# A change to a kernel

A Trainium2 kernel in Tile. Each change is traced through the code before it is run; then its result is given, and at the end why.

## The inputs

The reference program's inputs, by name, type and shape:

~~~text
x: float32 [8, 256, 1024]
ctx_4096: float32 [8, 256, 1024]
L0_attn_w_qkv: float32 [1024, 1536]
L0_attn_w_o: float32 [1024, 1024]
L0_xattn_Wq: float32 [1024, 1024]
L0_xattn_bq: float32 [1024]
L0_xattn_Wk: float32 [1024, 1024]
L0_xattn_bk: float32 [1024]
L0_ffn_qweight: int32 [8, 1024, 32]
L0_ffn_lut4: float32 [1024, 16]
L0_ffn_lut8: float32 [1024, 256]
L0_ffn_bias: float32 [1024]
~~~

## The kernel

This version passes the check below. Parts that the changes do not touch are left out, as marked.

~~~python
from contextlib import ExitStack
import concourse.bass as bass
import concourse.tile as tile
from concourse import mybir
from concourse.bass import ts
from concourse.masks import make_identity
from concourse._compat import with_exitstack
F32 = mybir.dt.float32
BF16 = mybir.dt.bfloat16
I32 = mybir.dt.int32
AF = mybir.ActivationFunctionType
ALU = mybir.AluOpType
AX = mybir.AxisListType
PSUM = bass.MemoryType.PSUM
P = 128
B, S, D = 8, 256, 1024
NT = B * S // P
KC = D // P
NST = S // P
HD = 32
NKV = 8
EPS = 1e-5
EST_T = 64.0
NEG = -3.0e38
ROPE_THETA = 10000.0
def run(steps):
    for _ in steps:
        pass
class InOrder:
    def __init__(self, tc, engine):
        self.tc, self.engine = tc, engine
    def __getattr__(self, name):
        issue = getattr(self.engine, name)
        return lambda *args, **kw: self.tc.keep_in_program_order(issue(*args, **kw))
@with_exitstack
def decoder_layer(
# ... lines 37 to 41 left out
    c_t: bass.AP,
    w_q: bass.AP,
    w_kv: bass.AP,
    w_o: bass.AP,
    wq: bass.AP,
# ... lines 47 to 57 left out
):
    nc = tc.nc
    const = ctx.enter_context(tc.tile_pool(name="const", bufs=1))
    small = ctx.enter_context(tc.tile_pool(name="small", bufs=4))
    dram = ctx.enter_context(tc.tile_pool(name="dram", bufs=1, space=bass.MemoryType.DRAM))
    p_tp = ctx.enter_context(tc.tile_pool(name="p_tp", bufs=2, space=PSUM))
    pe, dve, act, pool_e = (InOrder(tc, e) for e in (nc.tensor, nc.vector, nc.scalar, nc.gpsimd))
    matmul, transpose = pe.matmul, pe.transpose
    sync = InOrder(tc, nc.sync)
    def bank(pool, tag, bufs=None):
        return pool.tile([P, 512], F32, tag=tag, name=tag, bufs=bufs)
    ident = const.tile([P, P], F32, name="ident")
    make_identity(nc, ident)
    eps = const.tile([P, 1], F32, name="eps")
    dve.memset(eps, EPS)
    ones = const.tile([P, 1], F32, name="ones")
    dve.memset(ones, 1.0)
    causal = const.tile([P, S], F32, name="causal")
# ... lines 76 to 85 left out
    bqk = const.tile([P, 1], F32, name="bqk")
    wkq = const.tile([P, KC], F32, name="wkq")
    norms = const.tile([P, NT], F32, name="norms")
    mv1 = const.tile([P, NT, 2], F32, name="mv1")
    rs1 = const.tile([P, NT], F32, name="rs1")
    m_d = dram.tile([KC, P, D + 2], F32, name="m_d")
    wr_d = dram.tile([KC, P, D], F32, name="wr_d")
    wf_d = dram.tile([2, 2, P, 4, 512], F32, name="wf_d")
    u_d = dram.tile([D], F32, name="u_d")
    q_d = [dram.tile([2, P, 4, S], F32, name=f"q_d{b}") for b in range(B)]
    k_d = [dram.tile([P, 2, S], F32, name=f"k_d{b}") for b in range(B)]
    v_d = [dram.tile([P, NST, NKV * HD], F32, name=f"v_d{b}") for b in range(B)]
    h1_d = [dram.tile([P, D], F32, name=f"h1_d{t}") for t in range(NT)]
    h2_d = [dram.tile([P, D], F32, name=f"h2_d{t}") for t in range(NT)]
    def left_side(eng, a11, a12, a21, a22, s1, s2, s3, s4):
        sums = [
            lambda: eng.tensor_tensor(s1, a21, a22, ALU.add),
            lambda: eng.tensor_tensor(s2, s1, a11, ALU.subtract),
            lambda: eng.tensor_tensor(s3, a11, a21, ALU.subtract),
            lambda: eng.tensor_tensor(s4, a12, s2, ALU.subtract),
        ]
        return [None, a11, a12, s4, a22, s1, s2, s3], sums
    def right_side(eng, b11, b12, b21, b22, t1, t2, t3, t4):
        sums = [
            lambda: eng.tensor_tensor(t1, b12, b11, ALU.subtract),
            lambda: eng.tensor_tensor(t2, b22, t1, ALU.subtract),
            lambda: eng.tensor_tensor(t3, b22, b12, ALU.subtract),
            lambda: eng.tensor_tensor(t4, b21, t2, ALU.subtract),
        ]
        return [None, b11, b21, b22, t4, t1, t2, t3], sums
    def make(sums, n=4):
        for _ in range(min(n, len(sums))):
            sums.pop(0)()
    def classical(pool, a, w, n, put):
        banks = {}
        for j, k in ((0, 0), (0, 1), (1, 0), (1, 1)):
            for i in range(2):
                if k == 0:
                    banks[i] = bank(pool, "xz"[i])
                for q in range(4):
                    matmul(
                        banks[i][:, :n],
                        lhsT=a[i][k][:, q, :],
                        rhs=w[k][j][:, q, :],
                        start=k == 0 and q == 0,
                        stop=k == 1 and q == 3,
                    )
                    if q == 1:
                        yield
                if k:
                    put(i, j, banks[i])
                yield
    def winograd(pool, product, put, add, xbufs=None):
        xb = bank(pool, "x", xbufs)
        yield from product(1, xb, True)
        put(0, 0, xb)
        yield
        zb = bank(pool, "z")
        yield from product(2, zb, True)
        add(0, 0, zb)
        yield
        yield from product(6, xb, False)
        put(0, 1, xb)
        yield
        zb = bank(pool, "z")
        yield from product(5, zb, True)
        put(1, 1, zb)
        yield
        yield from product(7, xb, False)
        add(1, 1, xb)
        yield
        yield from product(3, zb, False)
        add(0, 1, zb)
        yield
        yield from product(4, xb, False)
        put(1, 0, xb)
        yield
    def token_rows(a, w, n=512):
        def product(i, ps, start):
            for k in range(4):
                matmul(
                    ps[:, :n],
                    lhsT=a[i][:, k, :],
                    rhs=w[i][:, k, :],
                    start=start and k == 0,
                    stop=k == 3,
                    skip_group_check=not start,
                )
                if k == 1:
                    yield
        return product
    def weight_rows(w, t):
        def product(i, ps, start):
            for d in range(4):
                if d == 2:
                    yield
                for k in range(4):
                    matmul(
                        ps[:, ts(d, P)],
                        lhsT=w[i][:, k, ts(d, P)],
                        rhs=t[i][:, k, :],
                        start=start and d == 0 and k == 0,
                        stop=k == 3,
                        skip_group_check=True,
                    )
        return product
    def quads(pool, src, tag, width=512):
        t = [pool.tile([P, 4, width], F32, name=f"{tag}{i}", tag=f"{tag}{i}") for i in range(7)]
        for i in (0, 2, 1, 3):
            sync.dma_start(t[i], src[i // 2, i % 2])
        return t
    def right_quads(eng, pool, src, tag, width=512):
        b11, b12, b21, b22, t1, t2, t4 = quads(pool, src, tag, width)
        return right_side(eng, b11, b12, b21, b22, t1, t2, b12, t4)
    def token_sides(side, pool, tag, t, bufs=1):
        s = pool.tile([P, 3, 4, P], F32, tag=tag, name=tag, bufs=bufs)
        low, high = slice(0, 4), slice(4, 8)
        sums = (s[:, 0], s[:, 1], t[:, 1, low], s[:, 2])
        if side is left_side:
            return side(pool_e, t[:, 0, low], t[:, 0, high], t[:, 1, low], t[:, 1, high], *sums)
        return side(pool_e, t[:, 0, low], t[:, 1, low], t[:, 0, high], t[:, 1, high], *sums)
    def transpose_rows(dst, srcs):
        for i, half in ((i, half) for i in range(len(srcs)) for half in range(2)):
            ps = bank(p_tp, "tp")
            for q in range(4):
                transpose(ps[:, ts(q, P)], srcs[i][:, ts(4 * half + q, P)], ident)
            to = dst[:, i, 4 * half : 4 * half + 4, :].rearrange("p k s -> p (k s)")
            (dve.tensor_copy if half else act.copy)(to, ps)
    def moments(t, mv):
        st = small.tile([P, 2, 6], F32, tag="st", name="st")
        for half in range(2):
            dve.bn_stats(st[:, half, :], t[:, ts(half, 512)])
        dve.bn_aggr(mv, st.rearrange("p a b -> p (a b)"))
    def deviations(mv):
        sd = small.tile([P, NT], F32, tag="sd", name="sd")[:, : mv.shape[1]]
        act.activation(sd, mv[:, :, 1], AF.Sqrt, bias=eps)
        return sd
    def normed(t, mv, rs):
        dve.tensor_scalar(t, t, mv[:, 0:1], rs, op0=ALU.subtract, op1=ALU.mult)
    def layernorm(t):
        mv = small.tile([P, 1, 2], F32, tag="mv", name="mv")
        moments(t, mv[:, 0])
        rs = small.tile([P, 1], F32, tag="rs", name="rs")
        dve.reciprocal(rs, deviations(mv))
        normed(t, mv[:, 0], rs)
    def dequant(pool, bits, planes, lut, width, bufs):
        leaves = 1 << (planes - 1)
        words = width // 32
        for oi in range(KC):
            qw = pool.tile([P, planes, D // 32], I32, tag="qw", name="qw", bufs=bufs)
            nc.sync.dma_start(qw, qweight[:planes, ts(oi, P), :].rearrange("b o w -> o b w"))
            lt = pool.tile([P, leaves, 2], F32, tag="lt", name="lt", bufs=bufs)
            nc.sync.dma_start(lt, lut[ts(oi, P), :].rearrange("o (k two) -> o k two", two=2))
            for i in range(0, D, width):
                m = pool.tile([P, planes, words, 32], I32, tag="m", name="m")
                dve.tensor_tensor(
                    m,
                    qw[:, :, i // 32 : i // 32 + words, None].to_broadcast([P, planes, words, 32]),
                    bits[:, None, None, :].to_broadcast([P, planes, words, 32]),
                    ALU.bitwise_and,
                )
                m3 = m.rearrange("p b w s -> p b (w s)")
                yield
                t = pool.tile([P, leaves, width], F32, tag="t", name="t", bufs=bufs)
                act.copy(t, lt[:, :, 0:1].to_broadcast([P, leaves, width]))
                dve.copy_predicated(
                    t,
                    m3[:, 0:1, :].to_broadcast([P, leaves, width]),
                    lt[:, :, 1:2].to_broadcast([P, leaves, width]),
                )
                for lev in range(1, planes):
                    yield
                    step = 1 << lev
                    n = leaves // step
                    dve.copy_predicated(
                        t[:, 0::step, :],
                        m3[:, lev : lev + 1, :].to_broadcast([P, n, width]),
                        t[:, step // 2 :: step, :],
                    )
                nc.sync.dma_start(wr_d[oi, :, i : i + width], t[:, 0, :])
                yield
    def transpose_weights(pool, put):
        def load(oi):
            row = pool.tile([P, D], F32, tag="row", name="row", bufs=2)
            nc.sync.dma_start(row, wr_d[oi])
            return row
        ahead = load(0)
        for oi in range(KC):
            row = ahead
            if oi + 1 < KC:
                ahead = load(oi + 1)
            for half in range(2):
                tp = bank(p_tp, "tp")
                for q in range(4):
                    transpose(tp[:, ts(q, P)], row[:, ts(4 * half + q, P)], ident)
                put(oi, tp, half)
                yield
    m_stack = ExitStack()
    m_pool = m_stack.enter_context(tc.tile_pool(name="m", bufs=1))
    third = (D + 2) // 3
    def weight_product():
        bq_bc = m_pool.tile([P, D], F32, name="bq_bc")
        nc.sync.dma_start(bq_bc, bq.partition_broadcast(P))
        wide = dq.tile([P, D], F32, tag="row", name="wide", bufs=2)
        nc.sync.dma_start(wide, bk.partition_broadcast(P))
        dve.tensor_tensor_reduce(
            wide, wide, bq_bc, 1.0, 0.0, op0=ALU.mult, op1=ALU.add, accum_out=bqk
        )
        def load(n, i):
            if i == 0:
                wk_n = m_pool.tile([P, KC, third], F32, tag="wk", name="wk", bufs=2)
                sync.dma_start(wk_n, wk[n])
                wks.append(wk_n)
            wq_i = m_pool.tile([P, KC, P], F32, tag="wq", name="wq", bufs=2)
            sync.dma_start(wq_i, wq[i])
            return wq_i
# ... lines 302 to 304 left out
        for k, (n, i) in enumerate(pieces):
            yield
            wq_i, wk_n = loaded.pop(0), wks[n]
            ps = bank(m_banks[-1], "xz"[k % 2])[:, :third]
            for q in range(KC):
                matmul(
# ... lines 311 to 318 left out
            if k + 2 < len(pieces):
                loaded.append(load(*pieces[k + 2]))
            m = m_pool.tile([P, 512], F32, tag="m", name="m", bufs=2)[:, :third]
            act.copy(m, ps)
            nc.sync.dma_start(m_d[i, :, ts(n, third)], m)
            if n == 2:
                u = D - 2 * third
                nc.sync.dma_start(u_d[ts(i, P)].rearrange("(p o) -> p o", o=1), m[:, u : u + 1])
                wide = dq.tile([P, D], F32, tag="row", name="wide", bufs=2)
                nc.sync.dma_start(wide, wk_t[ts(i, P), :])
                dve.tensor_tensor_reduce(
                    wide, wide, bq_bc, 1.0, 0.0, op0=ALU.mult, op1=ALU.add,
                    accum_out=wkq[:, i : i + 1],
                )
    product = weight_product()
    m_banks = []
    def products(n):
        for _ in range(2 * n):
            next(product, None)
            yield
    dq = m_stack.enter_context(tc.tile_pool(name="dq", bufs=1))
    bits = dq.tile([P, 32], I32, name="bits")
    low = dequant(dq, bits, 4, lut4, 128, 2)
    def low_steps(n):
        for _ in range(n):
            next(low, None)
    def put_low(oi, tp, half):
        stage = m_pool.tile([P, 512], F32, tag="m", name="stage", bufs=2)
        act.copy(stage, tp)
        to = wf_d[half, oi // 4, :, :, ts(oi % 4, P)]
        nc.sync.dma_start(to, stage.rearrange("p (q o) -> p q o", q=4))
    low_turned = transpose_weights(dq, put_low)
    s1_stack = ExitStack()
    p1 = s1_stack.enter_context(tc.tile_pool(name="p1", bufs=2, space=PSUM))
    w_pool = s1_stack.enter_context(tc.tile_pool(name="wa", bufs=1, side="right"))
    f_pool = s1_stack.enter_context(tc.tile_pool(name="f", bufs=2, side="right"))
    def tokens_of(b):
        xt = f_pool.tile([P, NST, KC, P], F32, tag="xt", name="xt")
        for half in range(2):
            for st in range(NST):
                low_high = slice(4 * half, 4 * half + 4)
                nc.sync.dma_start(xt[:, st, low_high], x_t[b, :, st, low_high])
                if b == 0 and st == 0:
                    for q in range(4):
                        nc.sync.dma_start(raw_q[2 * half][:, q], w_q[half, 0, :, q])
        return xt
    raw_q = [w_pool.tile([P, 4, 512], F32, name=f"wq{i}") for i in range(7)]
    xt_0 = tokens_of(0)
    cs = f_pool.tile([P, NST, 48], F32, name="cs", bufs=1)
    nc.sync.dma_start(cs, rope.rearrange("(s p) a -> p s a", p=P))
    nc.sync.dma_start(raw_q[1], w_q[0, 1])
    nc.sync.dma_start(raw_q[3], w_q[1, 1])
    b11, b12, b21, b22, t1, t2, t4 = raw_q
    w1q, w1q_sums = right_side(dve, b11, b12, b21, b22, t1, t2, b12, t4)
    nc.sync.dma_start(bits, bit)
    def rotate(acc, st, jn, to):
        n = HD * 4 * jn
        pairs = acc[:, :n].rearrange("p (r j i two) -> p r j i two", r=4, j=jn, two=2)
        order = "p (j r i two) -> p r j i two" if jn == 4 else "p (r j i two) -> p r j i two"
        ra = f_pool.tile([P, 512], F32, tag="ra", name="ra", bufs=5)
        rb = f_pool.tile([P, 512], F32, tag="rb", name="rb")
        pa, pb = (t[:, :n].rearrange(order, r=4, j=jn, two=2) for t in (ra, rb))
        cos, nsin, sin = (
            cs[:, st : st + 1, None, ts(i, 16)].to_broadcast([P, 4, jn, 16]) for i in range(3)
        )
        dve.tensor_tensor(pa[..., 0], pairs[..., 0], cos, ALU.mult)
        dve.tensor_tensor(pa[..., 1], pairs[..., 1], cos, ALU.mult)
        dve.tensor_tensor(pb[..., 0], pairs[..., 1], nsin, ALU.mult)
        dve.tensor_tensor(pb[..., 1], pairs[..., 0], sin, ALU.mult)
        pool_e.tensor_tensor(ra[:, :n], ra[:, :n], rb[:, :n], ALU.add)
        def turn():
            tp = bank(p_tp, "tp")
            for j in range(jn):
                transpose(tp[:, ts(j, P)], ra[:, ts(j, P)], ident)
            tp = tp[:, :n].rearrange("p (j s) -> p j s", j=jn)
            act.mul(to, tp, 1.0 / HD**0.5 if jn == 4 else 1.0)
        later.append((step + 7, turn))
    later = []
    begun = {}
    def begin(b):
        begun[b] = token_sides(left_side, f_pool, "sx", tokens_of(b), 2)
    raw_kv = quads(w_pool, w_kv, "wkv", NKV * HD)
    c11, c12, c21, c22, t1, t2, t4 = raw_kv
    w1kv, w1kv_sums = right_side(pool_e, c11, c12, c21, c22, t1, t2, c12, t4)
    def front(b):
        n_kv = NKV * HD
        k_t = f_pool.tile([P, 2, S], F32, tag="k_t", name="k_t", bufs=1)
        v = f_pool.tile([P, NST, NKV * HD], F32, tag="v", name="v", bufs=1)
        q_t = [f_pool.tile([P, 4, S], F32, tag=f"q_t{jb}", name="q_t", bufs=1) for jb in range(2)]
        acc = {}
        def put_q(st, half, ps):
            acc[st, half] = f_pool.tile([P, 512], F32, tag="acc", name="acc", bufs=4)
            act.copy(acc[st, half], ps)
            if (st, half) == (1, 0):
                finish_q(st, half)
        def add_q(st, half, ps):
            dve.tensor_tensor(acc[st, half], ps, acc[st, half], ALU.add)
            finish_q(st, half)
        def finish_q(st, half):
            rotate(acc[st, half], st, 4, q_t[half][:, :, ts(st, P)])
        def put_kv(st, half, ps):
            n = NKV * HD
            if half:
                act.copy(v[:, st, :], ps[:, :n])
                return
            acc[st] = f_pool.tile([P, 512], F32, tag="acc", name="acc", bufs=4)
            act.copy(acc[st][:, :n], ps[:, :n])
            if st == 1:
                rotate(acc[st], st, 2, k_t[:, :, ts(st, P)])
        def add_kv(st, half, ps):
            n = NKV * HD
            to = v[:, st, :] if half else acc[st][:, :n]
            dve.tensor_tensor(to, ps[:, :n], to, ALU.add)
            if not half:
                rotate(acc[st], st, 2, k_t[:, :, ts(st, P)])
        def whole_q(st, half, ps):
            put_q(st, half, ps)
            if (st, half) != (1, 0):
                finish_q(st, half)
        def whole_kv(st, half, ps):
            put_kv(st, half, ps)
            if (st, half) == (0, 0):
                rotate(acc[0], 0, 2, k_t[:, :, :P])
        if b:
            a, _ = begun.pop(b)
            yield from winograd(p1, token_rows(a, w1q), put_q, add_q)
        else:
            a = [[xt_0[:, st, 4 * k : 4 * k + 4, :] for k in range(2)] for st in range(NST)]
            yield from classical(p1, a, (raw_q[0:2], raw_q[2:4]), 512, whole_q)
        def keep_q():
            for jb in range(2):
                nc.sync.dma_start(q_d[b][jb], q_t[jb])
        later.append((step + 7, keep_q))
        if b:
            yield from winograd(p1, token_rows(a, w1kv, n_kv), put_kv, add_kv)
        else:
            yield from classical(p1, a, (raw_kv[0:2], raw_kv[2:4]), n_kv, whole_kv)
        def keep_kv():
            nc.sync.dma_start(k_d[b], k_t)
            nc.sync.dma_start(v_d[b], v)
        later.append((step + 7, keep_kv))
    at = {(0, n): (w1q_sums, 1) for n in (18, 21, 24, 27)} | {
        (1, n): (w1kv_sums, 1) for n in (2, 6, 10, 14)
    }
    step, steps, low_done = 0, 32 + 28 * (B - 1), 0
    for b in range(B):
        for n, _ in enumerate(front(b), 1):
            step += 1
            while later and later[0][0] <= step:
                later.pop(0)[1]()
            while low_done * (steps - 20) < 225 * (step - 20):
                low_steps(1)
                low_done += 1
            make(*at.get((b, n), ([], 0)))
            if n == 12 and b + 1 < B:
                begin(b + 1)
            if n in ((16, 19, 22, 25) if b else (26, 28, 30, 32)) and b + 1 < B:
                make(begun[b + 1][1], 1)
            if step == 160:
                next(product)
    m_banks.append(p1)
    for _, f in later:
        next(product)
        f()
    s1_stack.close()
    w_pool = ctx.enter_context(tc.tile_pool(name="w", bufs=1, side="right"))
    o_stack = ExitStack()
    p2 = o_stack.enter_context(tc.tile_pool(name="p2", bufs=1, space=PSUM))
    o_pool = o_stack.enter_context(tc.tile_pool(name="o", bufs=2, side="right"))
    a_stack = ExitStack()
    a_pool = a_stack.enter_context(tc.tile_pool(name="a", bufs=2, side="right"))
    fetched = {}
    def fetch_qkv(b):
        k_t = a_pool.tile([P, 2, S], F32, tag="k_t", name="k_t")
        sync.dma_start(k_t, k_d[b])
        q_t = []
        for jb in range(2):
            t = a_pool.tile([P, 4, S], F32, tag="q_t", name="q_t", bufs=3)
            sync.dma_start(t, q_d[b][jb])
            q_t.append(t)
        v = a_pool.tile([P, NST, NKV * HD], F32, tag="v", name="v")
        sync.dma_start(v, v_d[b])
        fetched[b] = q_t, k_t, v
    m_banks.append(p2)
    fetch_qkv(0)
    run(products(2))
    w2, w2_sums = right_quads(pool_e, w_pool, w_o, "w")
    o_ts = {}
    class Visit:
        def __init__(self, b, jb, st, j0, nj):
            self.b, self.jb, self.st, self.j0, self.nj = b, jb, st, j0, nj
            self.nk = P * (st + 1)
            self.soft = []
        def scores(self):
            q_t, k_t, self.v = fetched[self.b]
            self.ps = p2.tile([P, 4, 512], F32, tag="sc", name="sc")
            for j in range(self.nj):
                for r in range(4):
                    rows = slice(HD * r, HD * r + HD)
                    matmul(
                        self.ps[:, r, j * self.nk : (j + 1) * self.nk],
# ... lines 520 to 524 left out
        def largest(self, half):
            n, nk = 2 * self.nj, self.nk
            pr = a_pool.tile([P, n, nk], F32, tag="pr", name="pr", bufs=5)
            dve.tensor_tensor(
                pr,
                self.ps[:, 2 * half : 2 * half + 2, :].rearrange("p r (j t) -> p (r j) t", t=nk),
                causal[:, None, S - nk :].to_broadcast([P, n, nk]),
                ALU.add,
            )
            nm = small.tile([P, n], F32, tag="nm", name="nm")
            dve.tensor_reduce(nm, pr, AX.X, ALU.max, negate=True)
            self.soft.append((pr, nm))
        def exponentials(self, half):
            pr, nm = self.soft[half]
            n = 2 * self.nj
            sums = small.tile([P, n], F32, tag="sums", name="sums")
            for i in range(n):
                act.activation(
                    pr[:, i, :],
                    pr[:, i, :],
                    AF.Exp,
                    bias=nm[:, i : i + 1],
                    accum_out=sums[:, i : i + 1],
                )
            self.soft[half] = pr, sums
        def normalise(self, half):
            pr, sums = self.soft[half]
            n, nk = 2 * self.nj, self.nk
            rsum = small.tile([P, n], F32, tag="rsum", name="rsum")
            dve.reciprocal(rsum, sums)
            pool_e.tensor_tensor(pr, pr, rsum[:, :, None].to_broadcast([P, n, nk]), ALU.mult)
        def turn(self, i):
            st, nj = self.st, self.nj
            if i == 0:
                self.pt = a_pool.tile([P, st + 1, 4, nj, P], F32, tag="pt", name="pt")
            blocks = self.soft[i // 2][0].rearrange("p n (k s) -> p (n k) s", s=P)
            tp = bank(p_tp, "tp")
            for q in range(4):
                transpose(tp[:, ts(q, P)], blocks[:, 4 * (i % 2) + q, :], ident)
            to = self.pt[:, :, i, :, :]
            src = tp.rearrange("p (j k s) -> p k j s", j=nj, k=st + 1)
            (act.copy if st else dve.tensor_copy)(to, src)
        def values(self):
            b, st, nj = self.b, self.st, self.nj
            pv = bank(p_tp, "tp")[:, : nj * P]
            for kt in range(st + 1):
                for r in range(4):
                    matmul(
                        pv[HD * r : HD * r + HD, :],
                        lhsT=self.v[:, kt, ts(4 * self.jb + r, HD)],
                        rhs=self.pt[:, kt, r, :, :],
                        start=(kt == 0),
                        stop=(kt == st),
                        tile_position=(0, HD * r),
                    )
            j = 4 * self.jb + self.j0
            act.copy(o_ts[b][:, st, j : j + nj, :].rearrange("p k s -> p (k s)"), pv)
    def project(b):
        a, sums = token_sides(left_side, o_pool, "so", o_ts.pop(b))
        make(sums, 2)
        tiles = []
        for st in range(NST):
            t = o_pool.tile([P, D], F32, tag="h", name="h", bufs=3)
            nc.sync.dma_start(t, x[ts(NST * b + st, P), :])
            tiles.append(t)
        def add(st, half, ps):
            to = tiles[st][:, ts(half, 512)]
            dve.tensor_tensor(to, ps, to, ALU.add)
        for n, _ in enumerate(winograd(p2, token_rows(a, w2), add, add)):
            if n % 2:
                make(sums, 1)
            yield
        for st in range(NST):
            i = NST * b + st
            moments(tiles[st], mv1[:, i])
            nc.sync.dma_start(h1_d[i], tiles[st])
        yield
    def weights_turned(n):
        for _ in range(2 * n):
            next(low_turned, None)
            yield
    mw = []
    def cross_weights():
        m_stack.close()
        pool = ctx.enter_context(tc.tile_pool(name="mq", bufs=1))
        quad = {}
        for kh, dh in ((0, 0), (0, 1), (1, 1), (1, 0)):
            quad[dh, kh] = t = pool.tile([P, 4, 512], F32, name=f"m{dh}{kh}")
# ... lines 613 to 616 left out
        s1, s2, s4 = (pool.tile([P, 4, 512], F32, name=f"ms{i}") for i in range(3))
        mw.extend([None, a11, a12, s4, a22, s1, s2, a21])
        yield
        dve.tensor_tensor(s1, a21, a22, ALU.add)
        yield
        dve.tensor_tensor(s2, s1, a11, ALU.subtract)
        yield
        dve.tensor_tensor(a21, a11, a21, ALU.subtract)
        yield
        dve.tensor_tensor(s4, a12, s2, ALU.subtract)
        yield
    cross = cross_weights()
    ROUNDS = [(jb, *r) for jb in range(2) for r in ((0, 0, 4), (1, 0, 2), (1, 2, 2))]
    visits = [Visit(b, *r) for b in range(B) for r in ROUNDS]
    EACH = len(ROUNDS)
    LAG = 3
    class Beside:
        def __init__(self, portions, *parts):
            self.steps = chain(*(steps for steps, _ in parts))
            self.n, self.portions = sum(n for _, n in parts), portions
            self.done = self.taken = 0
        def fill(self):
            self.done += 1
            while self.taken * self.portions < self.n * min(self.done, self.portions):
                self.taken += 1
                next(self.steps, None)
    def chain(*its):
        for it in its:
            yield from it
    beside = Beside(4 * (EACH + LAG), (products(9), 18))
    for k in range(len(visits) + LAG):
        b = k // EACH
        now, last, older, oldest = (
            visits[k - n] if 0 <= k - n < len(visits) else None for n in range(LAG + 1)
        )
        if now:
            if k % EACH == 0:
                o_ts[b] = o_pool.tile([P, NST, KC, P], F32, tag="o_t", name="o_t")
# ... lines 655 to 659 left out
        if k in (45, 47, 48, 49, 50):
            next(cross)
        if k >= EACH and k % EACH == LAG and b < B:
            run(beside.steps)
            parts = [(project(b - 1), 15)]
            if b <= 4:
                parts.append((products(3), 6))
            if b == 5:
                run(low)
            if 5 <= b <= 6:
                parts.append((weights_turned(4), 8))
            beside = Beside(4 * EACH, *parts)
        if last:
            last.exponentials(1)
        if older:
            older.turn(0)
        if now:
            now.largest(0)
        beside.fill()
        if k % EACH == 3 and b + 1 < B:
            fetch_qkv(b + 1)
        if last:
            last.normalise(1)
        if older:
            older.turn(1)
        if now:
            now.exponentials(0)
            now.largest(1)
        beside.fill()
        low_steps(1)
        if older:
            older.turn(2)
        if now:
            now.normalise(0)
        beside.fill()
        if older:
            older.turn(3)
        low_steps(2)
        beside.fill()
    run(beside.steps)
    a_stack.close()
    s3_stack = ExitStack()
    c1_pool = s3_stack.enter_context(tc.tile_pool(name="c1", bufs=1))
    u_bc = c1_pool.tile([P, D], F32, name="u_bc")
# ... lines 704 to 708 left out
    def fetch_h(b):
        h[b] = []
        for st in range(NST):
            t = c1_pool.tile([P, D], F32, tag="h", name="h", bufs=6)
            nc.sync.dma_start(t, h1_d[NST * b + st])
            h[b].append(t)
    def norm_h(b):
        for st in range(NST):
            i = NST * b + st
            normed(h[b][st], mv1[:, i], rs1[:, i : i + 1])
    def q_begin(b):
        h_t = c1_pool.tile([P, NST, KC, P], F32, tag="h_t", name="h_t")
        transpose_rows(h_t, h[b])
        qs[b], sums = token_sides(right_side, c1_pool, "th", h_t)
        make(sums)
    def q_project(b):
        q2 = c1_pool.tile([P, KC, S], F32, tag="q2", name="q2")
        q2s[b] = q2
        def put(dh, st, ps):
            to = q2[:, 4 * dh : 4 * dh + 4, ts(st, P)]
            bias = wkq[:, 4 * dh : 4 * dh + 4, None].to_broadcast([P, 4, P])
            dve.tensor_tensor(to, ps.rearrange("p (d s) -> p d s", d=4), bias, ALU.add)
        def add(dh, st, ps):
            to = q2[:, 4 * dh : 4 * dh + 4, ts(st, P)]
            dve.tensor_tensor(to, ps.rearrange("p (d s) -> p d s", d=4), to, ALU.add)
        return winograd(p3, weight_rows(mw, qs.pop(b)), put, add, 2)
    def score(b):
        ct_b = c_pool.tile([P, KC, S], F32, tag="ct_b", name="ct_b")
        nc.sync.dma_start(ct_b, c_t[b])
        scale = 1.0 / D**0.5
        q2 = q2s.pop(b)
        softs[b] = []
        for st in range(NST):
            ps = bank(p3, "cross", 3)
            for d in range(KC):
                matmul(
# ... lines 745 to 750 left out
            uh = c_pool.tile([P, D], BF16, tag="junk", name="uh")
            own = small.tile([P, 1], F32, tag="own", name="own")
# ... lines 753 to 755 left out
            nm = small.tile([P, 1], F32, tag="nm2", name="nm2")
# ... lines 757 to 760 left out
            pr = c_pool.tile([P, S], F32, tag="pr2", name="pr2", bufs=2)
            sm = small.tile([P, 1], F32, tag="sm2", name="sm2")
            act.activation(pr, ps[:, :S], AF.Exp, bias=nm, scale=scale, accum_out=sm)
            rsum = small.tile([P, 1], F32, tag="rs2", name="rs2")
            dve.reciprocal(rsum, sm)
            softs[b].append((pr, rsum))
    def turn(b):
        turned = []
        for pr, rsum in softs[b]:
            tp = bank(p_tp, "tp")
            for q in range(NST):
                transpose(tp[:, ts(q, P)], pr[:, ts(q, P)], ident)
            pt = c_pool.tile([P, S], F32, tag="pt2", name="pt2", bufs=2)
            act.copy(pt, tp[:, :S])
            turned.append((pt, rsum))
        softs[b] = turned
    def values(b):
        c_b = c_pool.tile([P, NST, D], F32, tag="c_b", name="c_b")
        nc.sync.dma_start(c_b, c[b].rearrange("(c p) d -> p c d", p=P))
        tiles = h[b]
        for st, (pt, rsum) in enumerate(softs.pop(b)):
# ... lines 782 to 796 left out
    def f_begin(b):
        h_t = c_pool.tile([P, NST, KC, P], F32, tag="h_t2", name="h_t2")
        transpose_rows(h_t, h[b])
        fs[b], sums = token_sides(left_side, c_pool, "sf", h_t)
        make(sums)
        for st, t in enumerate(h[b]):
            sq = c_pool.tile([P, D], BF16, tag="junk", name="sq")
            i = NST * b + st
            act.activation(sq, t, AF.Square, accum_out=norms[:, i : i + 1])
            pool_e.tensor_tensor(t, t, bias_bc, ALU.add)
    def feed_forward(b):
        tiles = h.pop(b)
        def add(st, half, ps):
            to = tiles[st][:, ts(half, 512)]
            dve.tensor_tensor(to, ps, to, ALU.add)
            if (st, half) in ((0, 1), (1, 0)):
                parts[st] += 1
                if parts[st] == 2 - st:
                    layernorm(tiles[st])
                    nc.sync.dma_start(out[ts(NST * b + st, P), :], tiles[st])
        parts = [0, 0]
        return winograd(p3, token_rows(fs.pop(b), wf), add, add, 2)
    def beside(steps, **at):
        for n, _ in enumerate(steps, 1):
            if f"s{n}" in at:
                at[f"s{n}"]()
    high = const.tile([P, NT], I32, name="high")
    count = const.tile([1, 1], I32, name="count")
    def any_high():
        dve.tensor_scalar(high, norms, EST_T * EST_T, None, ALU.is_gt)
        most = small.tile([P, 1], F32, tag="most", name="most", bufs=1)
        dve.tensor_reduce(most, high, AX.X, ALU.max)
        ps = bank(p_tp, "tp")
        matmul(ps[:1, :1], lhsT=most, rhs=ones, start=True, stop=True)
        dve.tensor_copy(count, ps[:1, :1])
# ... lines 832 to 834 left out
    def norm_first():
        dve.reciprocal(rs1[:, :early], sd1)
        norm_h(0)
# ... lines 838 to 840 left out
    p3 = s3_stack.enter_context(tc.tile_pool(name="p3", bufs=1, space=PSUM))
    c_pool = s3_stack.enter_context(tc.tile_pool(name="c", bufs=1, side="right"))
    bias_bc = c_pool.tile([P, D], F32, name="bias_bc")
# ... lines 844 to 854 left out
        beside(q_project(i), s6=lambda: turn(i - 1), s8=lambda: values(i - 1))
# ... lines 856 to 864 left out
    p4 = ctx.enter_context(tc.tile_pool(name="p4", bufs=2, space=PSUM))
    found = nc.values_load(count[:1, :1], min_val=0, max_val=P)
    with tc.If(found > 0):
        with tc.tile_pool(name="d", bufs=1, side="right") as d_pool:
            bits_h = d_pool.tile([P, 32], I32, name="bits_h")
            nc.sync.dma_start(bits_h, bit)
            bias_h = d_pool.tile([P, D], F32, name="bias_h")
            nc.sync.dma_start(bias_h, f_bias.partition_broadcast(P))
            wh = [d_pool.tile([P, D], F32, name=f"wh{k}") for k in range(KC)]
            def put(oi, tp, half):
                for q in range(4):
                    act.copy(wh[4 * half + q][:, ts(oi, P)], tp[:, ts(q, P)])
            run(dequant(d_pool, bits_h, 8, lut8, 64, 1))
            run(transpose_weights(d_pool, put))
            for t in range(NT):
                hh = d_pool.tile([P, D], F32, tag="hh", name="hh")
                nc.sync.dma_start(hh, h2_d[t])
                h_t = d_pool.tile([P, 1, KC, P], F32, tag="h_t", name="h_t")
# ... lines 883 to 897 left out
                y = d_pool.tile([P, D], F32, tag="y", name="y")
# ... lines 899 to 901 left out
def _rope_table(np):
    inv_freq = (1.0 / ROPE_THETA ** (np.arange(0, HD, 2, dtype=np.float32) / np.float32(HD))).astype(
        np.float32
    )
    angles = np.arange(S, dtype=np.float32)[:, None] * inv_freq[None, :]
    cos, sin = np.cos(angles), np.sin(angles)
    return np.concatenate([cos, -sin, sin], axis=1).astype(np.float32)
def kernel(**inputs):
# ... lines 910 to 919 left out
    def blocks(w):
        return w.reshape(2, 4, P, 2, -1).transpose(0, 3, 2, 1, 4)
    def pieces(w, n, width):
        return w.reshape(KC, P, n, width).transpose(2, 1, 0, 3)
    arrays = {
# ... lines 925 to 941 left out
        "bit": np.tile(bit, (P, 1)),
# ... lines 943 to 945 left out
    args = [
        nc.dram_tensor(k, v.shape, mybir.dt.from_np(v.dtype), kind="ExternalInput").ap()
        for k, v in arrays.items()
    ]
    out = nc.dram_tensor("out", (B * S, D), F32, kind="ExternalOutput").ap()
# ... lines 951 to 955 left out
~~~

## The check

Each version is built for the chip and then run in the instruction-level simulator with its race detector on. The run must end, and the outputs must be finite and agree with the reference within bounds. A version can fail by a data race, a semaphore race, a deadlock, NaN or inf, wrong values, a read of memory that it has not written, or a refusal by the build. The simulator fills memory that was never written with NaN and refuses most reads of bytes that still belong to an earlier tile. Tile gives a tile its slot at its first write; tiles of one tag take their slots in the order in which the code first writes them, while other ready work may be reordered; a deadlock over slots is found when the kernel is built. The race detector takes semaphore waits and drains, with what follows from them, as order. Queue order serves between TensorE's matmuls and transposes, except in the row-tile case below; on another engine it does not order a compute instruction's write after an earlier compute instruction's read, whatever the distance. It also counts as data races, when nothing orders them, two engines on one PSUM bank and 32-partition quadrant, reads included; two matmuls from different row tiles of one tiling mode into one bank and quadrant; and two Pool instructions in which different Q7 cores both read or both write the same 16 partitions, the cores being counted from each operand's start partition. A wait on an engine's compute instruction covers its earlier compute instructions. Most reads of SBUF or PSUM bytes last written under another tensor's name are refused, padding included.

## Change 1, to the kernel above

~~~diff
--- before.py
+++ after.py
@@ -116,12 +116,20 @@
     def make(sums, n=4):
         for _ in range(min(n, len(sums))):
             sums.pop(0)()
-    def classical(pool, a, w, n, put):
+    def in_turn(*its):
+        its = list(its)
+        while its:
+            for it in list(its):
+                if next(it, its) is its:
+                    its.remove(it)
+                else:
+                    yield
+    def classical(pool, a, w, n, put, tags="xz"):
         banks = {}
         for j, k in ((0, 0), (0, 1), (1, 0), (1, 1)):
             for i in range(2):
                 if k == 0:
-                    banks[i] = bank(pool, "xz"[i])
+                    banks[i] = bank(pool, tags[i])
                 for q in range(4):
                     matmul(
                         banks[i][:, :n],
@@ -135,19 +143,19 @@
                 if k:
                     put(i, j, banks[i])
                 yield
-    def winograd(pool, product, put, add, xbufs=None):
-        xb = bank(pool, "x", xbufs)
+    def winograd(pool, product, put, add, xbufs=None, tags="xz"):
+        xb = bank(pool, tags[0], xbufs)
         yield from product(1, xb, True)
         put(0, 0, xb)
         yield
-        zb = bank(pool, "z")
+        zb = bank(pool, tags[1])
         yield from product(2, zb, True)
         add(0, 0, zb)
         yield
         yield from product(6, xb, False)
         put(0, 1, xb)
         yield
-        zb = bank(pool, "z")
+        zb = bank(pool, tags[1])
         yield from product(5, zb, True)
         put(1, 1, zb)
         yield
@@ -349,25 +357,34 @@
         nc.sync.dma_start(to, stage.rearrange("p (q o) -> p q o", q=4))
     low_turned = transpose_weights(dq, put_low)
     s1_stack = ExitStack()
-    p1 = s1_stack.enter_context(tc.tile_pool(name="p1", bufs=2, space=PSUM))
+    p1 = s1_stack.enter_context(tc.tile_pool(name="p1", bufs=1, space=PSUM))
     w_pool = s1_stack.enter_context(tc.tile_pool(name="wa", bufs=1, side="right"))
     f_pool = s1_stack.enter_context(tc.tile_pool(name="f", bufs=2, side="right"))
-    def tokens_of(b):
+    def tokens_of(b, between=()):
         xt = f_pool.tile([P, NST, KC, P], F32, tag="xt", name="xt")
+        between = list(between)
         for half in range(2):
             for st in range(NST):
                 low_high = slice(4 * half, 4 * half + 4)
                 nc.sync.dma_start(xt[:, st, low_high], x_t[b, :, st, low_high])
-                if b == 0 and st == 0:
-                    for q in range(4):
-                        nc.sync.dma_start(raw_q[2 * half][:, q], w_q[half, 0, :, q])
+                if between:
+                    between.pop(0)()
         return xt
     raw_q = [w_pool.tile([P, 4, 512], F32, name=f"wq{i}") for i in range(7)]
-    xt_0 = tokens_of(0)
+    raw_kv = [w_pool.tile([P, 4, NKV * HD], F32, name=f"wkv{i}") for i in range(7)]
+    def load_q(i):
+        for q in range(4):
+            nc.sync.dma_start(raw_q[i][:, q], w_q[i // 2, i % 2, :, q])
+    def load_kv(i):
+        nc.sync.dma_start(raw_kv[i], w_kv[i // 2, i % 2])
+    xt_0 = tokens_of(
+        0, (lambda: load_q(0), lambda: load_kv(0), lambda: load_q(2), lambda: load_kv(2))
+    )
     cs = f_pool.tile([P, NST, 48], F32, name="cs", bufs=1)
     nc.sync.dma_start(cs, rope.rearrange("(s p) a -> p s a", p=P))
-    nc.sync.dma_start(raw_q[1], w_q[0, 1])
-    nc.sync.dma_start(raw_q[3], w_q[1, 1])
+    for i in (1, 3):
+        load_q(i)
+        load_kv(i)
     b11, b12, b21, b22, t1, t2, t4 = raw_q
     w1q, w1q_sums = right_side(dve, b11, b12, b21, b22, t1, t2, b12, t4)
     nc.sync.dma_start(bits, bit)
@@ -375,7 +392,7 @@
         n = HD * 4 * jn
         pairs = acc[:, :n].rearrange("p (r j i two) -> p r j i two", r=4, j=jn, two=2)
         order = "p (j r i two) -> p r j i two" if jn == 4 else "p (r j i two) -> p r j i two"
-        ra = f_pool.tile([P, 512], F32, tag="ra", name="ra", bufs=5)
+        ra = f_pool.tile([P, n], F32, tag=f"ra{jn}", name="ra", bufs=4 if jn == 4 else 3)
         rb = f_pool.tile([P, 512], F32, tag="rb", name="rb")
         pa, pb = (t[:, :n].rearrange(order, r=4, j=jn, two=2) for t in (ra, rb))
         cos, nsin, sin = (
@@ -397,7 +414,6 @@
     begun = {}
     def begin(b):
         begun[b] = token_sides(left_side, f_pool, "sx", tokens_of(b), 2)
-    raw_kv = quads(w_pool, w_kv, "wkv", NKV * HD)
     c11, c12, c21, c22, t1, t2, t4 = raw_kv
     w1kv, w1kv_sums = right_side(pool_e, c11, c12, c21, c22, t1, t2, c12, t4)
     def front(b):
@@ -421,7 +437,7 @@
             if half:
                 act.copy(v[:, st, :], ps[:, :n])
                 return
-            acc[st] = f_pool.tile([P, 512], F32, tag="acc", name="acc", bufs=4)
+            acc[st] = f_pool.tile([P, n], F32, tag="acc_k", name="acc_k")
             act.copy(acc[st][:, :n], ps[:, :n])
             if st == 1:
                 rotate(acc[st], st, 2, k_t[:, :, ts(st, P)])
@@ -439,27 +455,26 @@
             put_kv(st, half, ps)
             if (st, half) == (0, 0):
                 rotate(acc[0], 0, 2, k_t[:, :, :P])
-        if b:
-            a, _ = begun.pop(b)
-            yield from winograd(p1, token_rows(a, w1q), put_q, add_q)
-        else:
-            a = [[xt_0[:, st, 4 * k : 4 * k + 4, :] for k in range(2)] for st in range(NST)]
-            yield from classical(p1, a, (raw_q[0:2], raw_q[2:4]), 512, whole_q)
         def keep_q():
             for jb in range(2):
                 nc.sync.dma_start(q_d[b][jb], q_t[jb])
-        later.append((step + 7, keep_q))
-        if b:
-            yield from winograd(p1, token_rows(a, w1kv, n_kv), put_kv, add_kv)
-        else:
-            yield from classical(p1, a, (raw_kv[0:2], raw_kv[2:4]), n_kv, whole_kv)
         def keep_kv():
             nc.sync.dma_start(k_d[b], k_t)
             nc.sync.dma_start(v_d[b], v)
-        later.append((step + 7, keep_kv))
-    at = {(0, n): (w1q_sums, 1) for n in (18, 21, 24, 27)} | {
-        (1, n): (w1kv_sums, 1) for n in (2, 6, 10, 14)
-    }
+        def kept(steps, keep):
+            yield from steps
+            later.append((step + 7, keep))
+        if b:
+            a, _ = begun.pop(b)
+            q_steps = winograd(p1, token_rows(a, w1q), put_q, add_q)
+            kv_steps = winograd(p1, token_rows(a, w1kv, n_kv), put_kv, add_kv, tags="uv")
+        else:
+            a = [[xt_0[:, st, 4 * k : 4 * k + 4, :] for k in range(2)] for st in range(NST)]
+            q_steps = classical(p1, a, (raw_q[0:2], raw_q[2:4]), 512, whole_q)
+            kv_steps = classical(p1, a, (raw_kv[0:2], raw_kv[2:4]), n_kv, whole_kv, "uv")
+        yield from in_turn(kept(q_steps, keep_q), kept(kv_steps, keep_kv))
+    at = dict(zip(((0, 18), (0, 22), (0, 28), (0, 31)), [(w1q_sums, 1)] * 4))
+    at |= dict(zip(((0, 29), (0, 32), (1, 2), (1, 6)), [(w1kv_sums, 1)] * 4))
     step, steps, low_done = 0, 32 + 28 * (B - 1), 0
     for b in range(B):
         for n, _ in enumerate(front(b), 1):
@@ -472,7 +487,7 @@
             make(*at.get((b, n), ([], 0)))
             if n == 12 and b + 1 < B:
                 begin(b + 1)
-            if n in ((16, 19, 22, 25) if b else (26, 28, 30, 32)) and b + 1 < B:
+            if n in ((16, 19, 22, 25) if b else (20, 22, 24, 26)) and b + 1 < B:
                 make(begun[b + 1][1], 1)
             if step == 160:
                 next(product)
@@ -643,7 +658,7 @@
     def chain(*its):
         for it in its:
             yield from it
-    beside = Beside(4 * (EACH + LAG), (products(9), 18))
+    beside = Beside(4 * (EACH + LAG), (products(10), 20))
     for k in range(len(visits) + LAG):
         b = k // EACH
         now, last, older, oldest = (
@@ -662,8 +677,9 @@
         if k >= EACH and k % EACH == LAG and b < B:
             run(beside.steps)
             parts = [(project(b - 1), 15)]
-            if b <= 4:
-                parts.append((products(3), 6))
+            if b <= 6:
+                n = 2 if b <= 5 else 1
+                parts.append((products(n), 2 * n))
             if b == 5:
                 run(low)
             if 5 <= b <= 6:
~~~

### Trace

1. Diff hunks in order.
 - `in_turn` is a round-robin over generators. `classical` and `winograd` take `tags`.
 - Pool `p1` goes from `bufs=2` to `bufs=1`. Its tags become x, z, u, v.
 - `tokens_of` takes `between`. `raw_kv` is allocated beside `raw_q`, with `load_q` and `load_kv` on `nc.sync`.
 - `ra` splits into `ra4` (4 slots) and `ra2` (3 slots, n=256). `acc_k` is new, with the pool's 2 slots.
 - `front` interleaves q and kv. The keeps move into `kept`. `at` and the `begun` step numbers change.
 - The phase-2 counts become `products(10)`, then `products(2)` for b≤5 and `products(1)` for b=6.

2. `in_turn`: `next(it, its) is its` holds only on exhaustion, since the generators yield None. The inner loop walks a copy, so `remove` skips nothing. `classical` yields 16 times and `winograd` 14, so `front` still gives 32 and 28 steps, and `steps` stays right. q's pull m is n=2m-1; kv's is n=2m.

3. PSUM: x, z, u, v at one bank each make 4, as 2 tags × 2 did, plus `p_tp` 2. Can one slot per tag block? In `winograd` the second `zb` is first written after `add(0, 0, zb)` has read the first. In `classical`, j=1 starts after both `put`s of j=0. The next b takes x only after `put(1, 0, xb)`. In stage 1 every reader comes earlier in the code than the next first write.

4. `later` for b≥1: q rotates at n=7, 19, 23, 27 and kv at n=8, 28. `step` is n-1 there, so turns fall due at n+6: 13, 25, 29, 33 and 14, 34. At most two or three `ra4` and two `ra2` are outstanding, inside 4 and 3. For b=0 the rotates are at 11, 12, 15, 16, 27, 31; this fits too. `acc` gets four tiles per b and `acc_k` two, each read by its own rotate.

5. Single-slot `q_t`, `k_t`, `v`: both keeps are appended when `front` ends (step 32 for b=0), due at 39, which is n=7 of the next b. The next `v` write is `put(0, 1)` at n=12; `q_t` is written at n=13 and `k_t` at n=14. The last turns (n=5, 6) precede the keeps in the FIFO. All these reads are emitted before the next tile's first write.

6. Weight sums overwrite `b12` with t3. For q that is the third sum, at (0,28); `classical` reads `raw_q[1]` for j=1, k=0 at n=17 to 23. For kv it is at (1,2), after the classical kv reads. t3 is used by product 7 at kv pull 9 (n=18), t4 made at (1,6) by product 4 at pull 13. Each DMA in `load_q` and `load_kv` covers quads 0 to 3, so every operand is written under its name. `begin(1)` at n=12 precedes its sums at 20 to 26.

7. SBUF grows by 2 KiB for `acc_k` and 1 KiB for `ra`. Part of the code is left out, so no total can be formed; the growth is small.

8. The tail: `for _, f in later: next(product); f()`. How many entries remain? For b=7 the steps run 201 to 228. The turn from n=23 is due at 229, from n=27 at 233, from n=28 at 234, and two keeps at 235. That is 5 entries. In the old order only the kv turn from n=28 and `keep_kv` remained: 2. So `product` now advances 5 times here, against 2.

9. Does the parity matter? Lines 311 to 318 are left out, and a mid-piece yield is not seen. The printed counts bear on it. `m_d[i, :, ts(n, third)]` with n to 2 and i to 7 gives 24 pieces. The old calls are 1 + 2 + 4 + 18 + 4·6 = 49 = 1 + 2·24. `products(n)` also calls `next` 2n times. This points to two yields per piece: call 1 stops before piece 0, call 2k+2 does the first half of piece k, call 2k+3 its second half. The old totals 3, 7, 25, 31, 37, 43, 49 are all odd, always at a piece boundary.

10. The new totals are 1, then 6, then 10 after `run(products(2))`, then 30 after `products(10)`, all even. After call 6, piece 2 is half done in `p1`'s x bank, and `s1_stack.close()` closes `p1`. Call 7 then finishes piece 2 in a tile of a closed pool, before any `p2` tile is written. Whether the builder objects there is not shown.

11. At k=9 (b=1), `run(beside.steps)` has brought the count to 30: piece 14, first half, in `bank(m_banks[-1], "xz"[0])`, the x bank of `p2`, which has `bufs=1`. The new parts are `project(0)` and then `products(2)`, chained. `project` opens with `xb = bank(pool, "x", xbufs)` from the same `p2`, xbufs None, so one slot. Its first matmul needs the x slot, held until piece 14's second half and `act.copy(m, ps)`. Those come with call 31, after all 15 steps of `project(0)`. Can PE run the second half early? `matmul` is `pe.matmul`, passed through `keep_in_program_order`, so it cannot. The new xb waits for a release that sits behind it on PE: a cycle.

12. A further look at phase 2: the new total is 52, and `next(product, None)` tolerates exhaustion. `cross_weights` closes `m_stack` at k=45, after the 24 fills from k=39 take all 25 steps. This place is sound.

13. Weighing: the slot cycle on `p2`'s x holds on every schedule, given the half-piece yield that the counts imply, and it is found when the kernel is built. The access to a tile of the closed `p1` comes earlier in the code and could instead be refused outright, but no printed line decides that. The interleaving itself looks sound. The forecast is a deadlock at the build.

Verdict before the run: it deadlocks (chance of passing: 12 in 100).

### Result

The version was refused by the build.

~~~text
ValueError: Not enough space for pool "f" with 65.375 kb per partition, max_allocated=0 in MemoryType.SB. There was 63.59375 kb per partition left
  Pool allocated at kernel.py:362
  line 968, in kernel: decoder_layer(tc, *args, out)
~~~

## Trying a fix

Pool "f" asks for 65.375 kb where 63.59375 kb is left. Its tags, in kb: xt 16, cs 0.375, `ra4` 8, `ra2` 3, rb 4, sx 12, k_t 2, v 2, q_t 8, acc 8, `acc_k` 2. Before the change `ra` took 10 and `acc_k` nothing: 62.375. The new `acc_k` tag and split `ra` add 3; step 7 left this uncounted. At least 1.78125 must go. Moving kv out of `acc` leaves at most two q tiles live there, so a 2 kb slot of `acc` is spare, and both splits stay. The patch also mends the separate fault of steps 8 to 11: the tail's five `next(product)` calls likely stop mid-piece. Two calls keep the totals odd, 3, 7, 27, 31, 35, 39, 43, 47, 49, as the new portions need.

~~~diff
--- before.py
+++ after.py
@@ -424,5 +424,5 @@
         acc = {}
         def put_q(st, half, ps):
-            acc[st, half] = f_pool.tile([P, 512], F32, tag="acc", name="acc", bufs=4)
+            acc[st, half] = f_pool.tile([P, 512], F32, tag="acc", name="acc", bufs=3)
             act.copy(acc[st, half], ps)
             if (st, half) == (1, 0):
@@ -493,6 +493,7 @@
                 next(product)
     m_banks.append(p1)
-    for _, f in later:
-        next(product)
+    for n, (_, f) in enumerate(later):
+        if n < 2:
+            next(product)
         f()
     s1_stack.close()
~~~

Pool "f" falls to 63.375 kb, 0.21875 kb under the limit. With three `acc` slots, each new q tile follows the code of a finished rotate, so no slot cycle arises. The tail ends on a piece boundary, so no product bank crosses from `p1` to `p2` or into `project`. What remains is a fault behind the space refusal, in the interleaved weight sums or left-out lines; the traced order makes that less likely than a pass. Chance of passing: 83 in 100.

The patched version passed the check.

The run confirms that three `acc` slots let pool `f` fit without a slot cycle; the patched version was not run on a chip. The patch cures the fault for the check, giving up one `acc` slot and three tail `next(product)` calls. The tail edit rests on a yield inferred in left-out lines; no run shows it was needed. "step 7 left this uncounted" is false: it counted the 3. By step 4, `ra4` could lose a slot instead.

## Why change 1 failed

The deciding rule is that a tag reserves `bufs` times its largest tile, however few are live at once; it comes from the code and the message's arithmetic. The kernel before the change was protected only by about 1.2 KiB of room left beside pool `f`. `raw_kv` took no part: seven 4 KiB tiles in either place.

On a chip. The build refuses this version, so no program exists and nothing reaches a chip.

The trace in hindsight. Step 7 went wrong. It counted the growth rightly, then closed on "no total can be formed; the growth is small". Every tile of `f` is printed.

The room could be bounded too. The Trainium skill gives about 208 KiB usable. Pool `wa` takes 56 + 28, `m` 37.375 and `dq` 19.25, leaving 67.375 KiB. The printed `const` and `small` tiles, padded to 32 bytes, take about 3.6 more. About 63.75 remains at most, too little for `f`. Step 4 had even found that the `ra` slots covered what was held.

Step 13's forecast missed too: the build stopped on space and reported no deadlock. Step 6 errs in a detail: each DMA of `load_q` covers one quad, and only the four together cover the tile. Step 10's "all even" is false, since its first total, 1, is odd. The even count of steps 10 and 11 (1 + 5 + 4 + 20 = 30) recounts, but the half-piece yield is inferred, and the slot cycle was not run. The patched version calls `next(product)` twice at the tail, so its pass does not test that prediction.

To carry over. When a change splits or adds a tag of a pool, or raises its `bufs` or tile size, sum the whole pool as `bufs` times the largest tile's bytes for each tag, and add up the pools open beside it against the usable SBUF, even for a growth of 3 KiB.
